# A change to a kernel

A Trainium2 kernel in raw Bass. Each change is traced through the code before it is run; then its result is given, and at the end why.

## The inputs

The reference program's inputs, by name, type and shape:

~~~text
L0_attn_x: float32 [2, 1024, 512]
L0_attn_Wu: float32 [512, 512]
L0_attn_bu: float32 [512]
L0_attn_Wv: float32 [512, 512]
L0_attn_bv: float32 [512]
L0_attn_Wg1: float32 [128, 512]
L0_attn_bg1: float32 [128]
L0_attn_Wg2: float32 [512, 128]
L0_attn_bg2: float32 [512]
L0_attn_conv_w: float32 [512, 1, 3]
L0_attn_conv_b: float32 [512]
L0_ffn_gate_weight: float32 [8, 512]
L0_ffn_wi: float32 [8, 512, 2048]
L0_ffn_wo: float32 [8, 2048, 512]
~~~

## The kernel

This version passes the check below. Parts that the changes do not touch are left out, as marked.

~~~python
from contextlib import ExitStack
import concourse.bass as bass
from concourse import mybir
ALU = mybir.AluOpType
ACT = mybir.ActivationFunctionType
F32 = mybir.dt.float32
F32R = mybir.dt.float32r
BF16 = mybir.dt.bfloat16
I32 = mybir.dt.int32
AX_X = mybir.AxisListType.X
P = 128
BATCH, SEQ, D = 2, 1024, 512
T = BATCH * SEQ
TILES = T // P
DC = D // P
E, INTER = 8, 2048
# ... lines 17 to 22 left out
GROUP = 4
GROUPS = TILES // GROUP
GT = GROUP * P
# ... lines 26 to 42 left out
HALF = 256
STEPS = INTER // HALF
# ... lines 45 to 53 left out
def tiles_of(n, b):
    return slice(0, SPLIT[n]) if b == 0 else slice(SPLIT[n], TILES)
GATE0, BU0, BV0, BG20, CB0, BG10, CW0, SMALL = 0, 32, 36, 40, 44, 48, 49, 64
def build_kernel(nc, x, wuT, wvT, wg1T, wg2T, small_in, wi, wo, out):
# ... lines 58 to 60 left out
    x1 = nc.dram_tensor("x1", [T + SLOTS, D], F32, kind="Internal").ap()
    with ExitStack() as ctx:
# ... lines 63 to 71 left out
        def put(name, shape, dt):
            t = at(name, shape, dt, top[0])
            top[0] += size(shape, dt)
            return t
# ... lines 76 to 82 stand in the diff
        wg2 = [put(f"wg2{k}", [P, D], F32R) for k in "hl"]
        ident = put("ident", [P, P], F32)
        tri = put("tri", [P, P], BF16)
        ones = put("ones", [P, P], BF16)
# ... lines 87 to 93 left out
        small = put("small", [P, SMALL], F32)
        expo = put("expo", [P, TILES], F32)
        mv = put("mv", [P, TILES, 2], F32)
        var = put("var", [P, TILES], F32)
        neg_mean = put("neg_mean", [P, TILES], F32)
        facts = put("facts", [P, TILES, FACTS], F32)
        rstd, shift = facts[:, :, RSTD], facts[:, :, SHIFT]
# ... lines 101 to 114 left out
        stats = put("stats", [P, GROUP, 6], F32)
        row_stats = put("row_stats", [P, TILES, 6], F32)
# ... lines 117 to 122 left out
        woh = put("woh", [P, 2, ICS, D], F32R)
        wol = put("wol", [P, 2, ICS, D], F32R)
# ... lines 125 to 131 left out
        ffn_top = top[0]
        rows = [at(f"rows{k}", [P, CHUNKS, D], F32, a_xt + 20 * KB + k * size([P, CHUNKS, D], F32)) for k in range(2)]
        dn = at("dn", [P, CHUNKS, D], F32, a_xn)
        raw_u = [at(f"raw_u{k}", [P, DC, D], F32, a_xt + 8 * KB * k) for k in range(2)]
# ... lines 136 to 142 stand in the diff
        xTh = [put("xTh0", [P, DC, GT], F32R)]
        xTl = [put("xTl0", [P, DC, GT], F32R)]
        xTh += [put("xTh1", [P, DC, GT], F32R)]
        xTl += [put("xTl1", [P, DC, GT], F32R)]
        gll = put("gll", [P, 2, DC, GT], F32R)
        hid = put("hid", [P, GT], F32)
        hh = put("hh", [P, GT], F32R)
        hl = put("hl", [P, GT], F32R)
        gate = put("gate", [P, GT], F32)
        ug = put("ug", [P, GT], F32)
# ... lines 153 to 158 stand in the diff
        t8 = put("t8", [P, 9, TILES], F32)
        a_batch = a_xTt + 4 * size([P, DC, GT // 2], F32)
        at_lane = at("at_lane", [P, TILES, P], F32, a_batch)
        at_place = at("at_place", [P, TILES, Q], F32, a_batch + size([P, TILES, P], F32))
        at_facts = at("at_facts", [P, TILES, FACTS, Q], F32, a_batch + size([P, TILES, P + Q], F32))
        assert max(top[0], ffn_top) <= nc.sbuf_usable_end, (top[0], ffn_top, nc.sbuf_usable_end)
        acc = [ctx.enter_context(nc.psum_tensor(f"acc{k}", [P, 512], F32)) for k in range(4)]
        psH = [ctx.enter_context(nc.psum_tensor(f"psH{k}", [P, 512], F32)) for k in range(2)]
        psT = [ctx.enter_context(nc.psum_tensor(f"psT{k}", [P, 512], F32)) for k in range(2)]
        ps_logitT = [acc[k][:, 0:PT] for k in (0, 1)]
        ps_logit = [acc[k][:, 0:MOST * E].rearrange("p (t e) -> p t e", e=E) for k in (2, 3)]
        ps_taken = acc[0][:, 0:E]
        ps_rank = [k[:, P:P + MOST * E].rearrange("p (t e) -> p t e", e=E) for k in (acc[2], psH[1])]
        ps_mean = acc[0][:, 0:E]
        ps_table = psH[0][:, 0:Q * FACTS].rearrange("p (f q) -> p q f", q=Q)
        def sem(name):
            return ctx.enter_context(nc.semaphore(name))
        class Layer:
            def __init__(self, n):
# ... lines 178 to 201 left out
                self.wi_lo = sem(f"wi_lo{n}")
# ... lines 203 to 210 left out
                self.eoT_done = sem(f"eoT_done{n}")
# ... lines 212 to 220 left out
        x_tile = [sem(f"x_tile{j}") for j in range(GROUP)]
        x_in = [sem(f"x_in{p}") for p in range(GROUP // PAIR, PAIRED)]
# ... lines 223 to 236 left out
        x1_tile = [sem(f"x1_tile{j}") for j in range(GROUP)]
        x1_in = [sem(f"x1_in{g}") for g in range(1, GROUPS)]
        n_xn0 = sem("n_xn0")
        n_var = sem("n_var")
        n_rstd = sem("n_rstd")
# ... lines 242 to 248 stand in the diff
        p_ring = sem("p_ring")
        a_h = sem("a_h")
        d_hh = sem("d_hh")
        d_hl = sem("d_hl")
        a_gate = sem("a_gate")
        d_ug = sem("d_ug")
        d_vg = sem("d_vg")
# ... lines 256 to 266 stand in the diff
        TURNED = (acc[0], acc[1], psH[1], psH[0])
        HELD = [(2, psH[1]), (0, psT[0]), (1, psT[1])]
        RING = 1 + 3 * DC
        def i_first(g, c):
            return 1 + RING * g + 3 * c
        def i_gate(g, c):
            return i_first(g, c) + (g == 0 and c == 0)
        def i_u(g, c):
            return i_first(g, c) + (g > 0 or c > 0)
        def i_v(g, c):
# ... lines 277 to 284 stand in the diff
            for j in (0, 2):
                sp.dma_start(xt[:, j, :], x_tiles[:, j, :]).then_inc(x_tile[j], 16)
            for p in range(GROUP // PAIR, PAIRED):
                q = slice(p * PAIR, (p + 1) * PAIR)
                sp.dma_start(xt[:, q, :], x_tiles[:, q, :]).then_inc(x_in[p - GROUP // PAIR], 16)
            def load_wi(s, e, u, k):
                sp.dma_start(raw_wi[k][:, :, :],
                             wi[bass.ds(e, 1), :, u * UNIT:(u + 1) * UNIT]
                             .rearrange("a (c p) i -> p (a c) i", p=P)).then_inc(s.wi_in[k], 16)
            def load_wo(s, e, u, k):
                sp.dma_start(raw_wo[k][:, :, :],
                             wo[bass.ds(e, 1), u * UNIT:(u + 1) * UNIT, :]
                             .rearrange("a (c p) d -> p (a c) d", p=P)).then_inc(s.wo_in[k], 16)
            for n, s in enumerate(layers):
                if n == 1:
                    def keep(g, s=s):
# ... lines 301 to 309 stand in the diff
                    if n == 1:
                        sp.wait_ge(p_uv, GROUP * (GROUPS - 1 + k))
                    load_wo(s, 0, k, k)
                    if n == 1:
                        keep(2 + k)
                def ahead(e, k, s=s):
                    done = e * STEPS + 2 * (k + 1)
                    sp.wait_ge(s.wi_lo, done)
                    load_wi(s, e + (k + 2) // UNITS, (k + 2) % UNITS, k % 2)
                    sp.wait_ge(s.wo_lo, done)
                    load_wo(s, e + (k + 2) // UNITS, (k + 2) % UNITS, k % 2)
                for k in range(CHUNKS):
                    sp.wait_ge(gathered[0][k], 16 * (E // 2) * n + 16)
                for k in range(UNITS):
                    ahead(0, k)
                    if n == 0:
                        q = slice(k * T // UNITS, (k + 1) * T // UNITS)
                        sp.dma_start(x1[q, :], x_rows[q, :]).then_inc(s.kept, 16)
                if n == 0:
                    sp.wait_ge(s.xT_done, TILES)
                    sp.wait_ge(s.var_done, BATCHES)
                    sp.dma_start(raw_u[0][:, :, :], wuT.rearrange("(c p) r -> p c r", p=P)).then_inc(w_raw_in, 16)
                    sp.dma_start(raw_u[1][:, :, :], wvT.rearrange("(c p) r -> p c r", p=P)).then_inc(w_raw_in, 16)
                    sp.dma_start(raw_g1[:, :, :], wg1T.rearrange("(c p) r -> p c r", p=P)).then_inc(w_raw_in, 16)
                    sp.dma_start(raw_g2[:, :], wg2T).then_inc(w_raw_in, 16)
# ... lines 335 to 339 left out
                if n == 0:
                    sp.wait_ge(uv_lo, 2 * DC)
                    sp.wait_ge(g_lo, 2)
                    sp.wait_ge(s.res_out, 48 * E)
                    x1_tiles = x1[0:T, :].rearrange("(n p) d -> p n d", p=P)
                    for j in (0, 2):
                        sp.dma_start(xt[:, j, :], x1_tiles[:, j, :]).then_inc(x1_tile[j], 16)
                    for g in range(1, GROUPS):
                        q = slice(g * GROUP, (g + 1) * GROUP)
                        sp.dma_start(xt[:, q, :], x1_tiles[:, q, :]).then_inc(x1_in[g - 1], 16)
            sp.wait_ge(layers[1].res_out, 48 * E)
        @block.gpsimd
        def _(pool):
            pool.memset(ident[:, :], 0.0).then_inc(pool_const, 1)
            pool.memset(tri[:, :], 1.0).then_inc(pool_const, 1)
            pool.memset(ones[:, :], 1.0).then_inc(pool_const, 1)
            pool.memset(mean_w[:, :], 1.0 / D).then_inc(pool_const, 1)
# ... lines 357 to 374 left out
            def power(g, q, var_sem, rstd_sem):
                pool.wait_ge(var_sem, g + 1)
                pool.tensor_tensor(rstd[:, q], var[:, q], expo[:, q], ALU.pow).then_inc(rstd_sem, 1)
                pool.wait_ge(rstd_sem, 2 * g + 1)
                pool.tensor_tensor(shift[:, q], neg_mean[:, q], rstd[:, q], ALU.mult).then_inc(rstd_sem, 1)
            def spread_facts(b, s):
                pool.wait_ge(s.place_done, b + 1)
                q = tiles_of(layers.index(s), b)
                r = slice(q.start, HALF_B[layers.index(s)] if b else q.stop)
                each = [P, r.stop - r.start, FACTS, Q]
                pool.tensor_tensor(at_facts[:, r], at_place[:, r, :].unsqueeze(2).to_broadcast(each),
                                   facts[:, r, :].unsqueeze(3).to_broadcast(each), ALU.mult).then_inc(s.facts_pool, 1)
            def gather(e, a, source, s):
                pool.wait_ge(s.src_set, e + 1)
                if not isinstance(e, int):
                    pool.sem_inc(may_send, 1)
                for k in range(CHUNKS):
# ... lines 392 to 405 stand in the diff
                spread_facts(0, s)
                if n == 1:
                    power(1, tiles_of(n, 1), s.var_done, s.rstd_done)
                spread_facts(1, s)
                source, target = ((x_rows, x1), (out[0:T, :], out))[n]
                if n == 1:
                    pool.wait_ge(s.kept, 16 * GROUPS)
# ... lines 413 to 417 left out
                def expert(e, a, more, s=s, source=source, target=target):
                    for i, (k, _) in enumerate(HELD):
                        m = ROWS[k]
                        pool.wait_ge(s.out_dve, 3 + 3 * e + i + 1)
                        if not isinstance(e, int):
                            pool.sem_inc(may_send, 1)
# ... lines 424 to 426 left out
                    if more:
# ... lines 428 to 435 left out
        def _(act):
            copy = ACT.Copy
            for j in (1, 3):
                act.dma_start(xt[:, j, :], x_tiles[:, j, :]).then_inc(x_tile[j], 16)
            for n, s in enumerate(layers):
                act.sem_inc(s.gelu_done, ICS)
# ... lines 442 to 449 stand in the diff
                    if p >= RING_P:
                        act.wait_ge(s.logits_done, p - RING_P + 1)
                    for t in range(PAIR * p, PAIR * p + PAIR):
                        act.wait_ge(s.xT_done, t + 1)
                        act.activation(xTt[:, t % RING_T, :], psT[t % 2][:, :], copy).then_inc(s.xT_copied, 1)
                def copy_logits(p, s=s):
# ... lines 456 to 458 left out
                    act.activation(lgT[:, p % 2, :], ps_logitT[p % 2], copy).then_inc(s.lgT_copied, 1)
# ... lines 460 to 463 left out
                if n == 0:
                    act.preload_act_table(ACT.Exp)
                    copy_tiles(0)
                    for p in range(1, PAIRED):
                        copy_tiles(p)
                        if p < PAIRED - 1:
                            copy_logits(p - 1)
                    exps(0)
                    copy_logits(PAIRED - 2)
                    copy_logits(PAIRED - 1)
                else:
                    copy_logits(0)
                    copy_logits(1)
                    copy_tiles(4)
                    copy_logits(2)
                    copy_logits(3)
                    copy_tiles(5)
# ... lines 481 to 483 left out
                    copy_tiles(6)
                    copy_tiles(7)
# ... lines 486 to 489 left out
                def wi_split(e, step, s=s):
# ... lines 491 to 493 left out
                    act.wait_ge(s.h_ready, ICS * STEPS * e + ICS * (step + 1))
                    act.activation(wih[:, step % 2, :, :],
                                   raw_wi[k][:, :, (step % 2) * HALF:(step % 2 + 1) * HALF],
                                   copy).then_inc(s.wi_hi, 1)
                def wo_split(e, step, s=s):
# ... lines 499 to 504 left out
                    act.activation(woh[:, step % 2, :, :],
                                   raw_wo[k][:, (step % 2) * ICS:(step % 2 + 1) * ICS, :],
                                   copy).then_inc(s.wo_hi, 1)
                def tokens(e, c, s=s):
                    act.wait_ge(s.tokT_done, DC * e + c + 1)
                    act.activation(dth[:, c, :], TURNED[c][:, 0:CAP], copy).then_inc(s.dt_hi, 1)
                base = 16 * (E // 2) * n
                def norm_rows(e, h, a, k, first=False, s=s, base=base):
# ... lines 513 to 516 left out
                    act.activation(dn[:, k, :], rows[a][:, k, :], ACT.Identity,
                                   bias=facts_now[:, a, k, SHIFT:SHIFT + 1],
                                   scale=facts_now[:, a, k, RSTD:RSTD + 1]).then_inc(s.dn_done, 1)
# ... lines 520 to 526 left out
                def gelus(e, step, s=s):
                    act.wait_ge(s.ht_lo, STEPS * e + step + 1)
                    for j in range(ICS):
                        ic = ICS * step + j
                        act.wait_ge(s.h_ready, 2 * ICS + ICS * STEPS * e + ic + 1)
                        act.activation(gel[:, step % 2, j, :], psH[j][:, 0:CAP],
                                       ACT.Gelu).then_inc(s.gelu_done, 1)
                def mixer_weights(i):
                    if i == 0:
                        act.wait_ge(w_raw_in, 64)
                        act.activation(wg1[0][:, :, :], raw_g1[:, :, :], copy).then_inc(g_hi, 1)
                        act.activation(wg2[0][:, :], raw_g2[:, :], copy).then_inc(g_hi, 1)
                    for step in (2 * i, 2 * i + 1):
                        k, c = divmod(step, DC)
                        act.activation((wu, wv)[k][0][:, c, :], raw_u[k][:, c, :], copy).then_inc(uv_hi, 1)
                def expert(h, side, last, s=s):
                    e = 2 * h + side
                    for i in range(PAIRS):
# ... lines 545 to 550 left out
                        if not last or b + 2 < STEPS:
# ... lines 552 to 557 left out
                        if not last or a + 2 < STEPS:
                            wo_split(e, a + 2)
                    for c in range(DC):
                        act.wait_ge(s.acc_done, DC * (PAIRS * e + PAIRS) + c + 1)
                        act.activation(eoT[:, c, :], acc[c][:, 0:CAP], copy).then_inc(s.eoT_done, 1)
# ... lines 563 to 566 left out
                    for a in range(2):
                        expert(h, a, False)
                expert(E // 2 - 1, 0, False)
                expert(E // 2 - 1, 1, True)
# ... lines 571 to 598 stand in the diff
                        act.wait_ge(d_hl, g)
                    act.activation(hid[:, :], acc[i_h(g) % 4][:, :], ACT.Relu,
                                   bias=small[:, BG10:BG10 + 1]).then_inc(a_h, 1)
                def glob_hi(i):
                    g, c = divmod(i, DC)
                    act.wait_ge(d_glob, i + 1)
                    if g >= 2:
# ... lines 606 to 611 stand in the diff
                for j in (1, 3):
                    act.dma_start(xt[:, j, :], x1_tiles[:, j, :]).then_inc(x1_tile[j], 16)
                norm(0, n_rstd, n_xn, GROUP // 2)
                take_xT(0)
                relu(0)
                for g in range(GROUPS):
                    more = g + 1 < GROUPS
                    for c in range(DC):
                        i = DC * g + c
                        act.wait_ge(p_ring, i_gate(g, c) + 1)
                        if i >= 1:
                            act.wait_ge(d_vg, i)
                        act.activation(gate[:, :], acc[i_gate(g, c) % 4][:, :], ACT.Sigmoid,
# ... lines 625 to 634 stand in the diff
                        if c == 2:
                            if more:
                                take_xT(g + 1)
                            else:
                                for p in (1, 2, 3):
                                    copy_tiles(p, nxt)
                        if c == 3:
                            if more:
                                relu(g + 1)
                act.preload_act_table(ACT.Exp)
                glob_hi(DC * GROUPS - 1)
        @block.vector
        def _(dve):
# ... lines 648 to 653 left out
            def lo(out, full, hi):
                return dve.tensor_tensor(out, full, hi.bitcast(F32), ALU.subtract)
            def moments(g, var_sem, loaded):
                for j in range(GROUP):
                    if loaded and (j == 0 or loaded[j] is not loaded[j - 1]):
                        dve.wait_ge(loaded[j], 16)
                    then(dve.bn_stats(stats[:, j, :], xt[:, g * GROUP + j, :]))
                spread(g, var_sem)
            def spread(g, var_sem):
                q = slice(g * GROUP, (g + 1) * GROUP)
                settle()
                for j in range(GROUP):
                    then(dve.bn_aggr(mv[:, g * GROUP + j, :], stats[:, j, :]))
                settle()
                then(dve.tensor_scalar(neg_mean[:, q], mv[:, q, 0], -1.0, None, ALU.mult))
                settle()
                dve.tensor_scalar(var[:, q], mv[:, q, 1], EPS, None, ALU.add).then_inc(var_sem, 1)
# ... lines 671 to 677 stand in the diff
                if loaded:
                    dve.wait_ge(loaded, 16)
                then(dve.bn_stats(row_stats[:, t, :], xt[:, t, :]))
            def batch_moments(b, s):
                q = tiles_of(layers.index(s), b)
                settle()
                for t in range(q.start, q.stop):
                    then(dve.bn_aggr(mv[:, t, :], row_stats[:, t, :]))
                settle()
                then(dve.tensor_scalar(neg_mean[:, q], mv[:, q, 0], -1.0, None, ALU.mult))
                settle()
                dve.tensor_scalar(var[:, q], mv[:, q, 1], EPS, None, ALU.add).then_inc(s.var_done, 1)
# ... lines 690 to 711 left out
            def place(b, s):
                q = tiles_of(layers.index(s), b)
                m = q.stop - q.start
                dve.wait_ge(s.rank_done, b + 1)
                dve.wait_ge(s.oh_done, b + 1)
                dve.tensor_tensor(r8[:, q, :], ps_rank[b][:, 0:m, :], ohb[:, q], ALU.mult).then_inc(s.rank_used, 1)
                dve.wait_ge(s.exp_done, b + 1)
                then(dve.tensor_reduce(t8[:, 6, q], sel[:, q], AX_X, ALU.add))
                dve.wait_ge(s.rank_used, b + 1)
                then(dve.tensor_reduce(t8[:, 2, q], r8[:, q, :], AX_X, ALU.add))
                settle()
                then(dve.tensor_scalar(t8[:, 3, q], t8[:, 2, q], P + 0.5, None, ALU.is_gt))
                then(dve.reciprocal(t8[:, 7, q], t8[:, 6, q]))
                settle()
                then(dve.scalar_tensor_tensor(t8[:, 4, q], t8[:, 2, q], 2 * P + 0.5, t8[:, 3, q], ALU.is_gt, ALU.add))
                then(dve.tensor_scalar(facts[:, q, WEIGHT], t8[:, 7, q], 0.5, None, ALU.mult))
                settle()
                then(dve.scalar_tensor_tensor(t8[:, 5, q], t8[:, 4, q], -float(P), t8[:, 2, q], ALU.mult, ALU.add))
                then(dve.scalar_tensor_tensor(t8[:, 8, q], t8[:, 1, q], -float(CHUNKS), t8[:, 4, q], ALU.mult, ALU.add))
                settle()
                if b == 0:
                    dve.wait_ge(pool_const, 12)
                dve.wait_ge(s.rstd_done, 2 * b + 2)
                dve.tensor_tensor(at_place[:, q, :], places[:, :].unsqueeze(1).to_broadcast([P, m, Q]),
                                  t8[:, 8, q].unsqueeze(2).to_broadcast([P, m, Q]), ALU.is_equal
                                  ).then_inc(s.place_done, 1)
# ... lines 738 to 742 left out
            def spread_facts(s):
# ... lines 744 to 746 left out
                dve.tensor_tensor(at_facts[:, r], at_place[:, r, :].unsqueeze(2).to_broadcast(each),
                                  facts[:, r, :].unsqueeze(3).to_broadcast(each), ALU.mult).then_inc(s.facts_dve, 1)
# ... lines 749 to 791 left out
            dve.tensor_tensor(gates[:, :, 0:E], small[:, GATE0:BU0].rearrange("p (c e) -> p c e", c=DC),
                              ps_mean.unsqueeze(1).to_broadcast([P, DC, E]), ALU.subtract).then_inc(gates_set, 1)
            then(dve.memset(one_col[:, :], 1.0))
            for n, s in enumerate(layers):
                dve.sem_inc(s.ht_lo, 2)
                dve.sem_inc(s.out_dve, 3)
                if n == 0:
                    dve.wait_ge(pool_const, 8)
                    dve.tensor_reduce(fold[:, :], ident[:, :].rearrange("p (c r) -> p r c", r=STRIP)[:, 0:E, :],
                                      AX_X, ALU.add).then_inc(fold_set, 1)
# ... lines 802 to 820 left out
                def wi_split(e, step, s=s):
                    k = (step // 2) % 2
                    dve.wait_ge(s.wi_hi, STEPS * e + step + 1)
                    lo(wil[:, step % 2, :, :], raw_wi[k][:, :, (step % 2) * HALF:(step % 2 + 1) * HALF],
                       wih[:, step % 2, :, :]).then_inc(s.wi_lo, 1)
                def wo_split(e, step, s=s):
                    k = (step // 2) % 2
                    dve.wait_ge(s.wo_hi, STEPS * e + step + 1)
                    lo(wol[:, step % 2, :, :], raw_wo[k][:, (step % 2) * ICS:(step % 2 + 1) * ICS, :],
                       woh[:, step % 2, :, :]).then_inc(s.wo_lo, 1)
                def tokens(e, c, s=s):
                    dve.wait_ge(s.dt_hi, DC * e + c + 1)
                    lo(dtl[:, c, :], TURNED[c][:, 0:CAP], dth[:, c, :]).then_inc(s.dt_lo, 1)
# ... lines 834 to 849 left out
                def hidden_split(e, step, s=s):
                    k = step % 2
                    dve.wait_ge(s.gelu_done, ICS + ICS * (STEPS * e + step + 1))
# ... lines 853 to 857 left out
                    dve.wait_ge(s.ht_hi, STEPS * e + step + 1)
                    lo(htl[:, k, :, :], gel[:, k, :, :], hth[:, k, :, :]).then_inc(s.ht_lo, 1)
                def mixer_weights(i):
                    if i == 0:
                        dve.wait_ge(g_hi, 2)
                        lo(wg1[1][:, :, :], raw_g1[:, :, :], wg1[0][:, :, :]).then_inc(g_lo, 1)
                        lo(wg2[1][:, :], raw_g2[:, :], wg2[0][:, :]).then_inc(g_lo, 1)
                    for step in (2 * i, 2 * i + 1):
# ... lines 866 to 868 left out
                        lo(w[1][:, c, :], raw_u[k][:, c, :], w[0][:, c, :]).then_inc(uv_lo, 1)
                def expert(h, side, last, sources, s=s):
                    e = 2 * h + side
                    for i in range(PAIRS):
# ... lines 873 to 884 left out
                        if not last or a + 2 < STEPS:
# ... lines 886 to 890 left out
                    for i, (k, bank) in enumerate(HELD):
# ... lines 892 to 897 left out
                        dve.scalar_tensor_tensor(out_rows, bank[0:m, :], facts_now[0:m, side, k, WEIGHT:WEIGHT + 1],
                                                 out_rows, ALU.mult, ALU.add).then_inc(s.out_dve, 1)
                with dve.Fori(0, E // 2 - 1) as h:
                    for a in range(2):
                        expert(h, a, False, True)
                expert(E // 2 - 1, 0, False, False)
                expert(E // 2 - 1, 1, True, False)
# ... lines 905 to 923 stand in the diff
                    dve.tensor_copy(hh[:, :], hid[:, :]).then_inc(d_hh, 1)
                    dve.wait_ge(d_hh, g + 1)
                    lo(hl[:, :], hid[:, :], hh[:, :]).then_inc(d_hl, 1)
                def glob_lo(i):
                    g, c = divmod(i, DC)
# ... lines 929 to 938 stand in the diff
                    dve.wait_ge(a_gate, i + 1)
                    dve.wait_ge(p_ring, i_u(g, c) + 1)
                    if i >= 1:
                        dve.wait_ge(d_glob, i)
                    dve.scalar_tensor_tensor(ug[:, :], acc[i_u(g, c) % 4][:, :], small[:, BU0 + c:BU0 + c + 1],
                                             gate[:, :], ALU.add, ALU.mult).then_inc(d_ug, 1)
# ... lines 945 to 948 left out
                    then(dve.tensor_tensor_scan(ug[:, :], one_col[:, :].to_broadcast([P, GT]), ug[:, :],
                                                start, ALU.mult, ALU.add))
                    if GROUP * (g - 1) + c >= 1:
                        adds(GROUP * (g - 1) + c - 1)
                    if c == DC - 1 and g + 1 < GROUPS:
                        split_h(g + 1)
                    dve.wait_ge(p_ring, i_v(g, c) + 1)
                    dve.scalar_tensor_tensor(vg[c % 2][:, :], acc[i_v(g, c) % 4][:, :],
                                             small[:, BV0 + c:BV0 + c + 1],
                                             gate[:, :], ALU.add, ALU.mult).then_inc(d_vg, 1)
                    settle()
                    dve.wait_ge(d_vg, i + 1)
# ... lines 961 to 978 stand in the diff
                moments(0, n_var, x1_tile)
                norm_half(n_rstd, n_xn0)
                xT_lo(0)
                split_h(0)
                for g in range(GROUPS):
                    more = g + 1 < GROUPS
                    for c in range(DC):
# ... lines 986 to 1003 stand in the diff
                for w in range(held - GROUP, held):
                    next_stats(w)
                batch_moments(0, nxt)
                choose(0, nxt)
                adds(held)
                next_stats(held)
                place(0, nxt)
                adds(held + 1)
                next_stats(held + 1)
                lane(0, nxt)
                lane(1, nxt)
# ... lines 1015 to 1018 left out
                batch_moments(1, nxt)
                lane(2, nxt)
        @block.tensor
        def _(pe):
# ... lines 1023 to 1033 left out
            def turn_bank(freed_by, value):
                k = len(turned)
                if k >= 2:
                    pe.wait_ge(*turned[k - 2])
                turned.append((freed_by, value))
                return psT[k % 2]
# ... lines 1040 to 1055 left out
            for n, s in enumerate(layers):
                pe.sem_inc(s.h_ready, 2 * ICS)
                pe.sem_inc(s.mm2a_done, 1)
                pe.sem_inc(s.acc_done, DC)
                def turn(p, s=s):
                    for t in range(PAIR * p, PAIR * p + PAIR):
# ... lines 1062 to 1065 left out
                        else:
                            pe.wait_ge(x_in[p - GROUP // PAIR], 16)
                        to = turn_bank(s.xT_copied, t + 1)
# ... lines 1069 to 1071 left out
                def logits(p, s=s):
                    pe.wait_ge(s.xT_copied, PAIR * p + PAIR)
                    if p == 0:
# ... lines 1075 to 1077 left out
                        else:
                            pe.wait_ge(d_vg, DC * GROUPS)
# ... lines 1080 to 1098 left out
                def ranks(b, s=s, n=n):
                    q = tiles_of(n, b)
                    m = q.stop - q.start
                    to = ps_rank[b][:, 0:m, :]
# ... lines 1103 to 1175 left out
                def mm1(e, step, k, w, s=s):
                    pe.wait_ge(s.wi_lo, STEPS * e + step + 1)
                    for j in range(ICS):
                        pe.wait_ge(s.gelu_done, ICS * (STEPS * e + step) + j + 1)
# ... lines 1180 to 1188 left out
                def mm2(e, step, k, w, s=s):
                    pe.wait_ge(s.wo_lo, STEPS * e + step + 1)
                    pe.wait_ge(s.ht_lo, 2 + STEPS * e + step + 1)
# ... lines 1192 to 1200 left out
                def turn_out(e, s=s):
                    pe.wait_ge(s.out_dve, 3 * e)
                    for c in range(DC):
                        pe.wait_ge(s.eoT_done, DC * e + c + 1)
# ... lines 1205 to 1213 left out
                def turn_last(s=s):
                    pe.wait_ge(s.out_dve, 3 * E)
                    for c in range(DC):
                        pe.wait_ge(s.eoT_done, DC * E + c + 1)
# ... lines 1218 to 1242 left out
                pe.wait_ge(s.wi_lo, 1)
                pe.addr_align(BLOCK, offset=BLOCK - 2, max_nops=0)
                with pe.Fori(0, E) as e:
                    pe.wait_ge(s.dn_done, CHUNKS * e + CHUNKS)
                    for c in range(DC):
                        if c < 2:
                            pe.wait_ge(s.eoT_done, DC * e + c + 1)
# ... lines 1250 to 1273 left out
                def bank(freed_by, value):
# ... lines 1275 to 1278 left out
                    return acc[u % 4][:, :]
                turned.clear()
                def turn_group(g):
                    pe.wait_ge(n_xn, g + 1)
                    if g == 0:
                        pe.wait_ge(n_xn0, 1)
                    for c in range(DC):
# ... lines 1286 to 1301 stand in the diff
                    if j == 0:
                        pe.wait_ge(d_gll, DC * (g + 1))
                    if w >= 2:
                        pe.wait_ge(d_addu, w - 1)
                    q = slice(j * P, (j + 1) * P)
# ... lines 1307 to 1310 left out
                def hidden(g):
                    a = g % 2
                    to = bank(a_h, g + 1)
                    for c in range(DC):
                        pe.wait_ge(n_xTl, DC * g + c + 1)
                        ins = product(to, (wg1[0][:, c, :], wg1[1][:, c, :]), (xTh[a][:, c, :], xTl[a][:, c, :]),
                                      c == 0, c == DC - 1)
                    ins.then_inc(p_ring, 1)
                def projection(g, w, c, freed_by):
                    a = g % 2
                    to = bank(freed_by, DC * g + c + 1)
                    r = slice(c * P, (c + 1) * P)
                    for k in range(DC):
                        ins = product(to, (w[0][:, k, r], w[1][:, k, r]), (xTh[a][:, k, :], xTl[a][:, k, :]),
# ... lines 1325 to 1335 stand in the diff
                    for c in range(DC):
                        if g == 0 and c == 0:
                            projection(g, wu, c, d_ug)
                        if c == 0:
                            pe.wait_ge(d_hl, g + 1)
                        to = bank(a_gate, DC * g + c + 1)
                        r = slice(c * P, (c + 1) * P)
                        product(to, (wg2[0][:, r], wg2[1][:, r]), (hh[:, :], hl[:, :]), True, True).then_inc(p_ring, 1)
                        if g > 0 or c > 0:
                            projection(g, wu, c, d_ug)
                        if c == DC - 1 and more:
                            hidden(g + 1)
                        projection(g, wv, c, d_vg)
                        if not more and c == 0:
                            turn(0, nxt)
                        if c == 2:
                            if more:
                                turn_group(g + 1)
                            else:
# ... lines 1355 to 1361 stand in the diff
                turn(4, nxt)
                logits(2, nxt)
                logits(3, nxt)
                folds(0, nxt, 1)
                folds(1, nxt, 1)
                turn(5, nxt)
                logits(4, nxt)
                folds(2, nxt, 1)
                logits(5, nxt)
                for p in (3, 4, 5):
# ... lines 1372 to 1378 stand in the diff
                    if j >= 1:
                        peek(1)
                for p in (6, 7):
                    turn(p, nxt)
                for p in (6, 7):
                    logits(p, nxt)
                for p in (6, 7):
                    folds(p, nxt, 1)
def kernel(L0_attn_x, L0_attn_Wu, L0_attn_bu, L0_attn_Wv, L0_attn_bv, L0_attn_Wg1, L0_attn_bg1, L0_attn_Wg2,
# ... lines 1388 to 1394 left out
    small = np.zeros((P, SMALL), np.float32)
    small[:, GATE0:BU0] = cols(np.asarray(L0_ffn_gate_weight).T)
    small[:, BU0:BV0] = cols(L0_attn_bu)
    small[:, BV0:BG20] = cols(L0_attn_bv)
    small[:, BG20:CB0] = cols(L0_attn_bg2)
# ... lines 1400 to 1421 left out
~~~

## The check

Each version is built for the chip and then run in the instruction-level simulator with its race detector on. The run must end, and the outputs must be finite and agree with the reference within bounds. A version can fail by a data race, a semaphore race, a deadlock, NaN or inf, wrong values, a read of memory that it has not written, or a refusal by the build. The simulator fills memory that was never written with NaN and refuses most reads of bytes that still belong to an earlier tile.

## Change 1, to the kernel above

~~~diff
--- before.py
+++ after.py
@@ -76,7 +76,9 @@
         a_xt = top[0]
         xt = put("xt", [P, TILES, D], F32)
         a_xn = top[0]
-        xn = put("xn", [P, TILES, D], F32)
+        xn = put("xn", [P, 2 * GROUP, D], F32)
+        late = put("late", [P, GROUP, D], F32)
+        soon = put("soon", [P, GROUP, D], F32)
         wu = [put(f"wu{k}", [P, DC, D], F32R) for k in "hl"]
         wv = [put(f"wv{k}", [P, DC, D], F32R) for k in "hl"]
         wg1 = [put(f"wg1{k}", [P, DC, DH], F32R) for k in "hl"]
@@ -136,7 +138,8 @@
         raw_g1 = at("raw_g1", [P, DC, DH], F32, a_xt + 16 * KB)
         raw_g2 = at("raw_g2", [P, D], F32, a_xt + 18 * KB)
         top[0] = shared
-        xT = put("xT", [P, DC, SEQ + 2], F32)
+        xT = put("xT", [P, DC, GT], F32)
+        conv_row = put("conv_row", [P, 4, D], F32)
         glh = put("glh", [P, 2, DC, GT], F32R)
         a_xTt = top[0]
         assert a_xTt >= shared + 32 * KB
@@ -153,6 +156,7 @@
         vg = [put(f"vg{k}", [P, GT], F32) for k in range(2)]
         xTt = at("xTt", [P, RING_T, D], F32, a_xTt)
         lgT = put("lgT", [P, 2, PT], F32)
+        held_row = lgT[0:1, :, :].rearrange("p a b -> p (a b)")
         sel = put("sel", [P, TILES, E], F32)
         ohb = put("ohb", [P, TILES, E], BF16)
         r8 = put("r8", [P, TILES, E], F32)
@@ -242,7 +246,17 @@
         n_xn = sem("n_xn")
         n_T = sem("n_T")
         n_xT = sem("n_xT")
-        n_pad = sem("n_pad")
+        rows_turned = sem("rows_turned")
+        rows_spread = sem("rows_spread")
+        late_free = sem("late_free")
+        late_in = sem("late_in")
+        soon_free = sem("soon_free")
+        soon_in = sem("soon_in")
+        soon_edge = sem("soon_edge")
+        row_held = sem("row_held")
+        conv_step = sem("conv_step")
+        conv_added = sem("conv_added")
+        soon_scaled = sem("soon_scaled")
         n_xTh = sem("n_xTh")
         n_xTd = sem("n_xTd")
         n_xTl = sem("n_xTl")
@@ -256,11 +270,6 @@
         d_glob = sem("d_glob")
         a_glh = sem("a_glh")
         d_gll = sem("d_gll")
-        a_conv = sem("a_conv")
-        d_tap = sem("d_tap")
-        d_conv = sem("d_conv")
-        p_conv = sem("p_conv")
-        d_addc = sem("d_addc")
         p_uv = sem("p_uv")
         d_addu = sem("d_addu")
         block = ctx.enter_context(nc.Block())
@@ -277,8 +286,8 @@
             return i_first(g, c) + (3 if c == DC - 1 and g < GROUPS - 1 else 2)
         def i_h(g):
             return i_u(g - 1, DC - 1) + 1 if g else 0
-        def convT(g, c):
-            return xn[:, GROUP * g + c, :]
+        def group_of(g):
+            return xn[:, GROUP * (g % 2):GROUP * (g % 2) + GROUP, :]
         @block.sync
         def _(sp):
             sp.dma_start(small[:, :], small_in).then_inc(small_loaded, 16)
@@ -301,9 +310,32 @@
                         sp.wait_ge(d_addu, GROUP * (g + 1))
                         q = slice(g * GROUP, (g + 1) * GROUP)
                         sp.dma_start(out_tiles[:, q, :], xt[:, q, :]).then_inc(s.kept, 16)
+                    def shift(g):
+                        this = group_of(g)
+                        sp.wait_ge(n_xn, g + 1)
+                        if g == 0:
+                            sp.wait_ge(n_xn0, 1)
+                        if g % 2:
+                            sp.dma_start(soon[P - 1:P, GROUP - 1, :], this[0:1, 0, :]).then_inc(soon_edge, 16)
+                        sp.wait_ge(late_free, g + 1)
+                        sp.dma_start(late[1:P, :, :], this[0:P - 1, :, :]).then_inc(late_in, 16)
+                        sp.dma_start(late[0:1, 1:GROUP, :], this[P - 1:P, 0:GROUP - 1, :]).then_inc(late_in, 16)
+                        if g % 2:
+                            sp.wait_ge(row_held, 16 * (g // 2 + 1))
+                            sp.dma_start(late[0:1, 0, :], held_row).then_inc(late_in, 16)
+                        else:
+                            sp.dma_start(held_row, this[P - 1:P, GROUP - 1, :]).then_inc(row_held, 16)
+                        sp.wait_ge(soon_free, g + 1)
+                        sp.dma_start(soon[0:P - 1, :, :], this[1:P, :, :]).then_inc(soon_in, 16)
+                        sp.dma_start(soon[P - 1:P, 0:GROUP - 1, :], this[0:1, 1:GROUP, :]).then_inc(soon_in, 16)
+                    shift(0)
+                    shift(1)
+                    shift(2)
                     keep(0)
+                    shift(3)
                     keep(1)
-                    sp.wait_ge(d_conv, DC * GROUPS)
+                    sp.wait_ge(n_xTl, DC * GROUPS)
+                    sp.wait_ge(conv_added, GROUPS)
                 for k in range(2):
                     load_wi(s, 0, k, k)
                 for k in range(2):
@@ -392,14 +424,50 @@
                     pool.indirect_dma_start(rows[a][:, k, :], None, source,
                                             bass.IndirectOffsetOnAxis(ap=src_now[:, a, k:k + 1], axis=0)
                                             ).then_inc(gathered[a][k], 16)
+            def convolve(g):
+                this = group_of(g)
+                q = slice(GROUP * g, GROUP * g + GROUP)
+                def by_row(k):
+                    return conv_row[:, k, :].unsqueeze(1).to_broadcast([P, GROUP, D])
+                step = 5 * g
+                if g == 0:
+                    pool.wait_ge(rows_spread, 4)
+                pool.wait_ge(late_in, 16 * (2 * (g + 1) + (g + 1) // 2))
+                pool.tensor_tensor(late[:, :, :], late[:, :, :], by_row(0), ALU.mult).then_inc(conv_step, 1)
+                pool.wait_ge(soon_in, 32 * (g + 1))
+                pool.wait_ge(row_held, 16 * (g // 2 + 1))
+                pool.wait_ge(n_T, DC * (g + 1))
+                pool.tensor_tensor(this, this, by_row(1), ALU.mult).then_inc(conv_step, 1)
+                pool.wait_ge(conv_step, step + 2)
+                pool.tensor_tensor(this, this, by_row(3), ALU.add).then_inc(conv_step, 1)
+                pool.wait_ge(conv_step, step + 3)
+                pool.tensor_tensor(this, this, late[:, :, :], ALU.add).then_inc(conv_step, 1)
+                pool.wait_ge(conv_step, step + 4)
+                if g % 2:
+                    pool.memset(late[0:1, 0, :], 0.0).then_inc(late_free, 1)
+                else:
+                    pool.sem_inc(late_free, 1)
+                    pool.wait_ge(soon_edge, 16 * (g // 2 + 1))
+                pool.tensor_tensor(soon[:, :, :], soon[:, :, :], by_row(2), ALU.mult).then_inc(soon_scaled, 1)
+                pool.wait_ge(soon_scaled, g + 1)
+                pool.tensor_tensor(this, this, soon[:, :, :], ALU.add).then_inc(conv_step, 1)
+                pool.wait_ge(conv_step, step + 5)
+                if g % 2:
+                    pool.sem_inc(soon_free, 1)
+                else:
+                    pool.memset(soon[:, GROUP - 1, :], 0.0).then_inc(soon_free, 1)
+                pool.tensor_tensor(xt[:, q, :], xt[:, q, :], this, ALU.add).then_inc(conv_added, 1)
             s0 = layers[0]
             for n, s in enumerate(layers):
                 if n == 1:
                     pool.wait_ge(n_var, 1)
-                    for c in (0, SEQ + 1):
-                        pool.memset(xT[:, :, c:c + 1], 0.0).then_inc(n_pad, 1)
+                    power(0, slice(0, GROUP), n_var, n_rstd)
+                    pool.memset(late[0:1, 0, :], 0.0).then_inc(late_free, 1)
+                    pool.sem_inc(soon_free, 1)
                     for g in range(GROUPS):
-                        power(g, slice(g * GROUP, (g + 1) * GROUP), n_var, n_rstd)
+                        if g + 1 < GROUPS:
+                            power(g + 1, slice((g + 1) * GROUP, (g + 2) * GROUP), n_var, n_rstd)
+                        convolve(g)
                 power(0, tiles_of(n, 0), s.var_done, s.rstd_done)
                 if n == 0:
                     power(1, tiles_of(n, 1), s.var_done, s.rstd_done)
@@ -442,8 +510,10 @@
                 act.sem_inc(s.eoT_done, DC)
                 def norm(g, rstd_sem, xn_sem, tiles=GROUP):
                     act.wait_ge(rstd_sem, 2 * (g + 1))
+                    if g >= 2:
+                        act.wait_ge(conv_added, g - 1)
                     for t in range(g * GROUP, g * GROUP + tiles):
-                        ins = act.activation(xn[:, t, :], xt[:, t, :], ACT.Identity,
+                        ins = act.activation(xn[:, t % (2 * GROUP), :], xt[:, t, :], ACT.Identity,
                                              bias=shift[:, t:t + 1], scale=rstd[:, t:t + 1])
                     ins.then_inc(xn_sem, 1)
                 def copy_tiles(p, s=s):
@@ -571,28 +641,18 @@
                 if n == 1:
                     break
                 nxt = layers[1]
-                def place(g):
-                    return 1 + (g % 2) * GT
                 def take_xT(g):
-                    if g == 2:
-                        act.wait_ge(d_tap, 2 * DC)
-                    if g == 3:
-                        act.wait_ge(d_conv, 2 * DC)
+                    if g >= 1:
+                        act.wait_ge(n_xTl, DC * g)
                     if g >= 2:
                         act.wait_ge(p_ring, i_v(g - 2, DC - 1) + 1)
                     for c in range(DC):
                         act.wait_ge(n_T, DC * g + c + 1)
-                        act.activation(xT[:, c, place(g):place(g) + GT], psT[c % 2][:, :], copy).then_inc(n_xT, 1)
+                        act.activation(xT[:, c, :], psT[c % 2][:, :], copy).then_inc(n_xT, 1)
                         if g == 0 and c % 2 == 1:
                             continue
                         act.wait_ge(n_xT, DC * g + c + 1)
-                        act.activation(xTh[g % 2][:, c, :], xT[:, c, place(g):place(g) + GT],
-                                       copy).then_inc(n_xTh, 1)
-                def conv_mid(g):
-                    for c in range(DC):
-                        act.activation(convT(g, c), xT[:, c, place(g):place(g) + GT], ACT.Identity,
-                                       bias=small[:, CB0 + c:CB0 + c + 1],
-                                       scale=small[:, CW0 + 3 * c + 1:CW0 + 3 * c + 2]).then_inc(a_conv, 1)
+                        act.activation(xTh[g % 2][:, c, :], xT[:, c, :], copy).then_inc(n_xTh, 1)
                 def relu(g):
                     act.wait_ge(p_ring, i_h(g) + 1)
                     if g >= 1:
@@ -606,6 +666,10 @@
                         act.wait_ge(p_uv, GROUP * (g - 1))
                     act.activation(glh[:, g % 2, c, :], vg[c % 2][:, :], copy).then_inc(a_glh, 1)
                 x1_tiles = x1[0:T, :].rearrange("(n p) d -> p n d", p=P)
+                act.wait_ge(s.wi_lo, STEPS * E)
+                for k in range(4):
+                    act.wait_ge(rows_turned, k + 1)
+                    act.activation(conv_row[:, k, :], acc[k][:, :], copy).then_inc(rows_spread, 1)
                 act.wait_ge(uv_lo, 2 * DC)
                 act.wait_ge(g_lo, 2)
                 act.wait_ge(s.res_out, 48 * E)
@@ -625,10 +689,8 @@
                                        bias=small[:, BG20 + c:BG20 + c + 1]).then_inc(a_gate, 1)
                         if i >= 1:
                             glob_hi(i - 1)
-                        if c == 0:
-                            conv_mid(g)
-                            if not more:
-                                copy_tiles(0, nxt)
+                        if c == 0 and not more:
+                            copy_tiles(0, nxt)
                         if c == 1:
                             if more:
                                 norm(g + 1, n_rstd, n_xn)
@@ -671,7 +733,7 @@
             def norm_half(rstd_sem, xn0_sem):
                 dve.wait_ge(rstd_sem, 1)
                 for t in range(GROUP // 2, GROUP):
-                    ins = dve.tensor_scalar(xn[:, t, :], xt[:, t, :], mv[:, t, 0:1], rstd[:, t:t + 1],
+                    ins = dve.tensor_scalar(xn[:, t % (2 * GROUP), :], xt[:, t, :], mv[:, t, 0:1], rstd[:, t:t + 1],
                                             ALU.subtract, ALU.mult)
                 ins.then_inc(xn0_sem, 1)
             def tile_stats(t, loaded=None):
@@ -905,19 +967,17 @@
                 if n == 1:
                     break
                 nxt = layers[1]
-                def column(g):
-                    return 1 + (g % 2) * GT
                 def xT_lo(g):
                     for c in range(DC):
                         if g == 0 and c % 2 == 1:
                             dve.wait_ge(n_xT, c + 1)
-                            dve.tensor_copy(xTh[0][:, c, :], xT[:, c, column(g):column(g) + GT]).then_inc(n_xTd, 1)
+                            dve.tensor_copy(xTh[0][:, c, :], xT[:, c, :]).then_inc(n_xTd, 1)
                             dve.wait_ge(n_xTd, c // 2 + 1)
                         else:
                             dve.wait_ge(n_xTh, DC // 2 * (g > 0) + DC * max(g - 1, 0) + (c if g else c // 2) + 1)
                         if c == 0 and g >= 2:
                             dve.wait_ge(p_ring, i_v(g - 2, DC - 1) + 1)
-                        lo(xTl[g % 2][:, c, :], xT[:, c, column(g):column(g) + GT],
+                        lo(xTl[g % 2][:, c, :], xT[:, c, :],
                            xTh[g % 2][:, c, :]).then_inc(n_xTl, 1)
                 def split_h(g):
                     dve.wait_ge(a_h, g + 1)
@@ -929,10 +989,8 @@
                     dve.wait_ge(a_glh, i + 1)
                     lo(gll[:, g % 2, c, :], vg[c % 2][:, :], glh[:, g % 2, c, :]).then_inc(d_gll, 1)
                 def adds(w):
-                    dve.wait_ge(p_conv, w + 1)
-                    dve.tensor_tensor(xt[:, w, :], psT[w % 2][:, :], xt[:, w, :], ALU.add).then_inc(d_addc, 1)
+                    dve.wait_ge(conv_added, w // GROUP + 1)
                     dve.wait_ge(p_uv, w + 1)
-                    dve.wait_ge(d_addc, w + 1)
                     dve.tensor_tensor(xt[:, w, :], psH[w % 2][:, :], xt[:, w, :], ALU.add).then_inc(d_addu, 1)
                 def chain(g, c):
                     i = DC * g + c
@@ -961,18 +1019,6 @@
                     if g % 2 == 0:
                         then(dve.tensor_copy(carry[:, c:c + 1], ug[:, GT - 1:GT]))
                     dve.tensor_tensor(vg[c % 2][:, :], vg[c % 2][:, :], ug[:, :], ALU.mult).then_inc(d_glob, 1)
-                def tap(g, k):
-                    q = column(g) + k - 1
-                    if k == 0:
-                        dve.wait_ge(n_pad, 2)
-                    else:
-                        dve.wait_ge(n_xT, DC * (g + 2 - g % 2))
-                    for c in range(DC):
-                        dve.wait_ge(d_tap if k else a_conv, DC * g + c + 1)
-                        dve.scalar_tensor_tensor(
-                            convT(g, c), xT[:, c, q:q + GT],
-                            small[:, CW0 + 3 * c + k:CW0 + 3 * c + k + 1], convT(g, c),
-                            ALU.mult, ALU.add).then_inc(d_conv if k else d_tap, 1)
                 def next_stats(w):
                     dve.wait_ge(d_addu, w + 1)
                     tile_stats(w)
@@ -986,18 +1032,12 @@
                         chain(g, c)
                         if c == 0 and more:
                             moments(g + 1, n_var, [x1_in[g]] * GROUP)
-                        if c == 1:
-                            tap(g, 0)
                         if c == 2:
                             if more:
                                 xT_lo(g + 1)
                             if g >= 2:
                                 for w in range(GROUP * (g - 2), GROUP * (g - 1)):
                                     next_stats(w)
-                            if not more:
-                                tap(g, 2)
-                        if c == 3 and more:
-                            tap(g, 2)
                 glob_lo(DC * GROUPS - 1)
                 held = GROUP * (GROUPS - 1)
                 adds(held - 1)
@@ -1286,16 +1326,8 @@
                         to = turn_bank(n_xT, DC * g + c + 1)
                         for j in range(GROUP):
                             ins = pe.transpose(to[:, j * P:(j + 1) * P],
-                                               xn[:, GROUP * g + j, c * P:(c + 1) * P], ident[:, :])
+                                               group_of(g)[:, j, c * P:(c + 1) * P], ident[:, :])
                         ins.then_inc(n_T, 1)
-                def turn_conv(g, j):
-                    if j == 0:
-                        pe.wait_ge(d_conv, DC * (g + 1))
-                    to = turn_bank(d_addc, GROUP * g + j + 1)
-                    for c in range(DC):
-                        ins = pe.transpose(to[:, c * P:(c + 1) * P], convT(g, c)[:, j * P:(j + 1) * P],
-                                           ident[:, :])
-                    ins.then_inc(p_conv, 1)
                 def times_wu(g, j):
                     w = GROUP * g + j
                     a = g % 2
@@ -1325,11 +1357,19 @@
                                       k == 0, k == DC - 1)
                     ins.then_inc(p_ring, 1)
                 nxt = layers[1]
+                pe.wait_ge(s.eoT_done, DC * (E + 1))
+                for k in range(4):
+                    for c in range(DC):
+                        col = CB0 + c if k == 3 else CW0 + 3 * c + k
+                        ins = pe.transpose(acc[k][:, c * P:(c + 1) * P], small[:, col:col + 1].to_broadcast([P, P]),
+                                           ident[:, :])
+                    ins.then_inc(rows_turned, 1)
                 pe.wait_ge(x1_tile[0], 16)
                 warm(WARM_X1)
                 turn_group(0)
                 pe.wait_ge(g_lo, 2)
                 pe.wait_ge(uv_lo, 2 * DC)
+                pe.wait_ge(rows_spread, 4)
                 hidden(0)
                 for g in range(GROUPS):
                     more = g + 1 < GROUPS
@@ -1355,7 +1395,6 @@
                                 for p in (1, 2, 3):
                                     turn(p, nxt)
                         if g >= 1:
-                            turn_conv(g - 1, c)
                             times_wu(g - 1, c)
                 logits(0, nxt)
                 logits(1, nxt)
@@ -1372,7 +1411,6 @@
                     folds(p, nxt, 1)
                 peek(1)
                 for j in range(GROUP):
-                    turn_conv(GROUPS - 1, j)
                     times_wu(GROUPS - 1, j)
                     if j == 0:
                         ranks(0, nxt, 1)
~~~

### Trace

1. The diff in order.
 - SBUF: `xn` falls to 8 tiles; `late` and `soon` (4 tiles each) are new.
 - `xT` falls to `[P, DC, GT]`; `conv_row` is new.
 - `held_row` is partition 0 of `lgT`.
 - Semaphores: `n_pad`, `a_conv`, `d_tap`, `d_conv`, `p_conv`, `d_addc` go; eleven come.
 - `convT` becomes `group_of`.
 - SP: `shift(g)` DMAs; the wait on `d_conv` is replaced.
 - GpSimd: `convolve(g)`, and `power` one group ahead.
 - ScalarE: `norm` uses a ring of 8 tiles, `take_xT` has new waits, `conv_mid` goes, `conv_row` copies are added.
 - VectorE: `tap` goes; `adds` waits on `conv_added`.
 - TensorE: `turn_conv` goes; transposes of `small` columns into `acc[0..3]` are added.

2. Space. Old `xn` took 16*512*4 = 32768 bytes; new `xn`+`late`+`soon` take 16384+8192+8192 = 32768. Old `xT` took 4*1026*4 = 16416; new `xT`+`conv_row` take 8192+8192 = 16384. With `glh` at 16384, `a_xTt` is `shared` + 32768, which meets `a_xTt >= shared + 32 * KB` exactly. Nothing grows.

3. `conv_row` setup. TensorE waits `eoT_done` for DC*(E+1), the DC of `act.sem_inc(s.eoT_done, DC)` plus DC*E, so ScalarE has read every `acc` bank. It transposes 4 columns per bank, columns 44+c for k=3 and 49+3c+k otherwise, fp32 into fp32 PSUM. ScalarE waits `rows_turned` k+1 and copies; `hidden(0)` comes after `rows_spread` 4. The printed lines do not show what `warm` writes, so it is left. ScalarE's write of `conv_row` follows `wi_lo` STEPS*E, so the layer's raw `wi` is consumed. GpSimd waits `rows_spread` 4 before its first use.

4. `late_in` counts. `shift` issues 2 DMAs for even g and 3 for odd g. Running totals are 32, 80, 112, 160; `16 * (2 * (g + 1) + (g + 1) // 2)` gives 32, 80, 112, 160. Can DMAs of a later group fill an earlier count, the hazard the Trainium skill names for DMAs sharing a semaphore? `shift(g+1)` waits `late_free` g+2, which GpSimd raises only after its wait on group g's total. Closed. `soon_in` totals 32*(g+1) are gated by `soon_free` in the same way.

5. `soon` edge. For g=0, `soon[P-1, GROUP-1]` comes from `shift(1)`, and `convolve(0)` waits `soon_edge` 16. Then the memset zeroes column GROUP-1 and raises `soon_free` to 2; `shift(1)` leaves the corner zero, which is the end of batch 0. `shift(3)` overwrites that corner after `n_xn` 4, and `norm(3)` waited `conv_added` 2, so `convolve(1)` has finished with it. `convolve(2)` waits `soon_edge` 32.

6. `late` corner. The opening memset gives zero for g=0; `held_row` fills it for g=1; `convolve(1)` clears it for g=2; `held_row` fills it for g=3. Each change reaches SP through `late_free` and returns through `late_in`. Every byte is written before it is read.

7. `convolve` ordering. `conv_step` grows 5 per group: late*row0, this*row1, +row3, +late, +soon. Waits at step+2, +3, +4 and +5 separate the dependent GpSimd operations, which the Trainium skill requires only across cores; `soon_scaled` covers the other. All operands are in SBUF, legal for GpSimd. The in-place write of `this` follows `n_T`, `late_in`, `soon_in` and `row_held`, so TensorE and the DMAs have read it; the edge read of group 1 was awaited in `convolve(0)`.

8. `norm(2)` reuses the slots of group 0 after `conv_added` 1; `norm(3)` those of group 1 after 2. The final GpSimd add to `xt` follows ScalarE's read through `n_xn`, and VectorE's `adds(w)` follows `conv_added` w//4+1.

9. Deadlock. `convolve(0)` needs `shift(1)`, hence `norm(1)`, issued at g=0. `convolve(2)` needs `norm(3)`, issued at g=2, which needs `convolve(1)`. `keep(0)` before `shift(3)` needs `adds(3)`, issued in `chain(2, 0)`. `power(3)` before `convolve(2)` needs `moments(3)` at g=2. No cycle.

10. `take_xT(g)` rewrites the single `xT` after `n_xTl` DC*g, which the last VectorE reader raises. Layer 1's `load_wi` waits `n_xTl` 16 and `conv_added` 4, covering `xT` and `conv_row`.

11. `held_row` as storage. It is `lgT[0:1, :, :]`, 2*256 = 512 floats. Within the mixer, `shift(2)` rewrites it after `late_free` 3, so the read by `shift(1)` is complete through `late_in` 80. Who writes `lgT` next? ScalarE: `act.activation(lgT[:, p % 2, :], ps_logitT[p % 2], copy)`, from `copy_logits(0)` and `copy_logits(1)` of layer 1. These cover partition 0, both halves.

12. Is the last reader, `sp.dma_start(late[0:1, 0, :], held_row)` in `shift(3)`, ordered before that? Its completion raises only `late_in`, to 160. The only waiter is `convolve(3)`, whose outward signals after it include `conv_added` 4. So an order needs a path from `convolve(3)` to `copy_logits(0)`.

13. The path is sought backwards. `copy_logits(0)` consumes `logits(0, nxt)`, which TensorE issues right after its group loop. The last `times_wu` there is w=11, waiting `d_addu` 10, thus `adds(9)`, thus `conv_added` 3. The printed wait `pe.wait_ge(d_vg, DC * GROUPS)` reaches `chain(3, 3)`, preceded by `adds(10)`: again `conv_added` 3. The turns for p=0..3 use tiles 0..7. ScalarE's own last wait on `conv_added` is for 2, in `norm(3)`; `glob_hi(15)` waits on `d_glob` 16 and `p_uv` 8.

14. Could an unseen, unchanged line supply the order? None can name `conv_added` or `late_in`, which are new. A wait on `d_addu` 13 would need `adds(held)`, which VectorE issues after `choose(0, nxt)`, itself fed by the first batch's logits and so by `copy_logits(0)`; that wait would be circular. SP's `conv_added` wait feeds only later weight loads.

15. Does `late_free` 4 help? It precedes `conv_added` 3 on GpSimd and permits the DMA to be issued. It does not say the DMA has finished: the Trainium skill says only the full completion count means that. ScalarE may therefore overwrite `lgT` partition 0 while the copy to `late` is unfinished.

16. Weighing. Counts, space, pad values and the xn ring close. The one open access is the read of `held_row` in `shift(3)` against layer 1's first `lgT` writes. The copy will often finish early in time, but no semaphore chain joins them, so the race detector should report it. A data race is forecast.

Verdict before the run: it fails with a data race (chance of passing: 14 in 100).

### Result

The version failed with a data race.

~~~text
RaceCondition: Single-core race (core 0)
WRITE(lgT_131) without proper synchronization with prior op READ(lgT_131) that updates late_in to 160, but this WRITE only waited on late_in >= 112. The prior op is SDMA packets on HWDGE queue of SP (qSPDynamicHW) engines 0,1,2,3,4,5,6,7,8,9,10,11,12,13,14,15 (#106 on engine 0).
Prior Instruction I-300 :  SP DMACopy wait:S[row_held]>=32 out=[dt.float32@late_51_set:[[2048, 1], [32, 16], [1, 32]]] in=[dt.float32@lgT_131_set:[[512, 1], [32, 16], [1, 32]]] queue=qSPDynamicHW mode=Copy oob_is_err=True cce_op=AluOpType.bypass single_packet=False ant_dge_precooked=False  update:S[late_in]+=16
Current Instruction I-1763 : ACT Activation wait:S[logits_done1]>=1 out=[dt.float32@lgT_131_set:[[512, 128], [1, 256]]] in=[dt.float32@acc0_set:[[512, 128], [1, 256]], 0, 1, 0] func=ActivationFunctionType.Copy  update:S[lgT_copied1]++1
~~~

## Trying a fix

Step 15, with 11 to 14. I-300 is the `held_row` read in `shift(3)`, lifting `late_in` to 160; I-1763 is `copy_logits(0)`, ordered only behind 112. The repair must supply 160 before ScalarE's first layer 1 `lgT` write, whose queue then covers later copies.

~~~diff
--- before.py
+++ after.py
@@ -543,4 +543,5 @@
                     copy_logits(PAIRED - 1)
                 else:
+                    act.wait_ge(late_in, 16 * (2 * GROUPS + GROUPS // 2))
                     copy_logits(0)
                     copy_logits(1)
~~~

With `GROUPS` 4 the wait asks for 160, the full total, so all reads of `held_row` have ended before either half of `lgT` is written. `shift(3)` needs `late_free` 4, `row_held` 32 and `adds(3)`, none of which needs layer 1 logits, so no cycle is seen. No space or increment is added. The remaining risk is a second race that this one hid, perhaps through a left-out line. Chance of passing: 85 in 100.

The patched version passed the check.

The pass confirms the cause and the count: `late_in` ends at 160 without the logits, so the wait closes no cycle. The patch cures the race, and the feared hidden second race did not show; nothing was run on a chip. It gives up the overlap of layer 1's first logit copies with the last `late` DMAs, but does not hold ScalarE for `convolve(3)`. The change otherwise stays whole.

## Why change 1 failed

Bytes that a DMA reads may be rewritten by a compute engine once the DMA's full completion count has reached that engine, by its own wait or through a chain of waits. A smaller count does not tell which bytes have been moved.

Before the change, the printed lines used `lgT` for the logits alone and showed no DMA that read it, so no such order was needed.

A chip is exposed too: ScalarE could overwrite the row and spoil the `late` corner. How often that would happen: not run.

The trace in hindsight. The forecast was right, for the reported cause. Steps 11 to 13 and 15 decided it, and their numbers hold.

Step 14 is false in one clause: "feeds only later weight loads". After `sp.wait_ge(conv_added, GROUPS)` SP also runs `keep(2 + k)`, an output store. Neither leads ScalarE to `copy_logits(0)`, so the finding stands.

Step 14 also rested on the left-out body of `choose`, and step 13 on left-out lines of the layer 1 logits. The message settles that doubt for the reported write. Step 3 left open what `warm` writes; the patched version passed the check, which says nothing of the chip there.

To carry over. When a change lends part of an existing tile to a DMA as scratch, find the next compute engine that writes those bytes and trace whether its waits, direct or through other engines, reach the full completion count of each DMA that reads them; permission to issue such a DMA is not enough.
